# A change to a kernel

A Trainium2 kernel in Tile for eight cores. Each change is traced through the code before it is run; then its result is given, and at the end why.

## The inputs

From the reference program:

~~~python
kernel_name = 'mk_adj_resnorm_d1_adj_r2_7b90ea'
_drawn_inputs = setup_float32
def setup_float32(seed: int=0):
    np.random.seed(seed)
    _w = jnp.asarray
    def _rec_inputs():
        import jax
        import jax.numpy as jnp
        _gk = jax.random.key(0)
        x = -0.000929 + 1 * jax.random.normal(jax.random.fold_in(_gk, 1), (1354, 256), jnp.float32)
        _w = (1.0 + jnp.arange(1354, dtype=jnp.float32)) ** (-0.5)
        _w = _w / _w.mean()
        _pij = jnp.clip(0.0118168 * _w[:, None] * _w[None, :], 0.0, 1.0)
        _a = jax.random.uniform(jax.random.fold_in(_gk, 2), (1354, 1354)) < _pij
        _af = _a.astype(jnp.float32)
        _af = _af * jax.random.uniform(jax.random.fold_in(_gk, 3), (1354, 1354), jnp.float32, 0.05, 5.22011)
        adj = _af
        return (x, adj)
    x, adj = _rec_inputs()
    def _L0_gnn_setup():
        import jax, jax.numpy as jnp
        import numpy as np
        N = 1024
        HID = 256
        H = 8
        key = jax.random.key(0)
        ks = jax.random.split(key, 8)
        x = jax.random.normal(ks[0], (N, HID), dtype=jnp.float32)
        sp = jax.random.normal(ks[1], (N, N), dtype=jnp.float32)
        zero_mask = jax.random.uniform(ks[2], (N, N)) < 0.2
        spatial_encoding = jnp.where(zero_mask, 0.0, sp)
        edge_encoding = jax.random.normal(ks[3], (N, N), dtype=jnp.float32)
        s = 1.0 / np.sqrt(HID)
        Wq = jax.random.normal(ks[4], (HID, HID * H), dtype=jnp.float32) * s
        Wk = jax.random.normal(ks[5], (HID, HID * H), dtype=jnp.float32) * s
        Wv = jax.random.normal(ks[6], (HID, HID * H), dtype=jnp.float32) * s
        Wout = jax.random.normal(ks[7], (HID * H, HID), dtype=jnp.float32) * (1.0 / np.sqrt(HID * H))
        return {'x': x, 'spatial_encoding': spatial_encoding, 'edge_encoding': edge_encoding, 'Wq': Wq, 'Wk': Wk, 'Wv': Wv, 'Wout': Wout}
    _L0_gnn_all = _L0_gnn_setup()
    _L0_gnn_in = {k: v for k, v in _L0_gnn_all.items() if k in ('Wq', 'Wk', 'Wv', 'Wout')}
    del _L0_gnn_all
    return {'x': x, 'adj': adj, 'L0_gnn_Wq': _L0_gnn_in['Wq'], 'L0_gnn_Wk': _L0_gnn_in['Wk'], 'L0_gnn_Wv': _L0_gnn_in['Wv'], 'L0_gnn_Wout': _L0_gnn_in['Wout']}
def setup_float32(seed=0):
    import zlib
    import numpy as np
    out = dict(_drawn_inputs(seed))
    spreads = {}
    factors = {}
    for name, (base, spread) in spreads.items():
        noise = np.random.default_rng([zlib.crc32(name.encode()), seed]).standard_normal(out[name].shape)
        drawn = base * np.exp(spread * noise) if base else spread * noise
        out[name] = jnp.asarray(drawn.astype(out[name].dtype))
    for name, factor in factors.items():
        out[name] = (out[name] * factor).astype(out[name].dtype)
    return out
def setup_inputs():
    return {k: jnp.asarray(v).astype(jnp.bfloat16) for k, v in setup_float32(0).items()}
~~~

## The kernel

This version passes the check below.

~~~python
import concourse.bass as bass
from concourse import mybir
BF = mybir.dt.bfloat16
F32 = mybir.dt.float32
I32 = mybir.dt.int32
ALU = mybir.AluOpType
ACT = mybir.ActivationFunctionType
AX = mybir.AxisListType
ET = mybir.EngineType
N, D, H = 1354, 256, 8
GROUPS = [list(range(8))]
KP = [128] * 10 + [75]
ADJ_MAX, RL_MIN, RL_MAX = 20.0, 1e-30, 1e8
VAL_MAX = 1e5
B = 8
CHUNKS = [
    dict(nq=256, q0=0, piece=0, sub=0, group=0, t0=0),
    dict(nq=256, q0=256, piece=1, sub=0, group=0, t0=2),
    dict(nq=256, q0=512, piece=2, sub=0, group=1, t0=0),
    dict(nq=256, q0=768, piece=2, sub=1, group=2, t0=0),
    dict(nq=256, q0=1024, piece=3, sub=0, group=3, t0=0),
    dict(nq=74, q0=1280, piece=4, sub=0, group=4, t0=0),
]
OUT_GROUPS = [
    dict(nt=4, q0=0, tq=128),
    dict(nt=2, q0=512, tq=128),
    dict(nt=2, q0=768, tq=128),
    dict(nt=2, q0=1024, tq=128),
    dict(nt=1, q0=1280, tq=74),
]
POOL_SUMS = 1
LAST = 4
PIECES = [(1, 32), (1, 32), (2, 32), (1, 32), (1, 11)]
def input_shard_spec():
    return {"L0_gnn_Wout": (("core_a", "core_b", "hbm"), None)}
def kernel(tc, ins, outs):
    nc = tc.nc
    x, adj = ins["x"], ins["adj"]
    w_in = {n[1]: ins["L0_gnn_W" + n[1]] for n in ("Wq", "Wk", "Wv")}
    wout = ins["L0_gnn_Wout"]
    out = outs[0]
    with (
        tc.manual_schedule(engines={ET.PE, ET.DVE, ET.Activation, ET.Pool, ET.SP}),
        tc.sbuf_pool(name="const", bufs=1) as cp,
        tc.sbuf_pool(name="work", bufs=3) as wp,
        tc.sbuf_pool(name="prob", bufs=6) as pp,
        tc.psum_pool(name="ps_s", bufs=3) as pss,
    ):
        every_e = [cp.tile([128, 8, a, 11, w], BF, name=f"every_e{i}") for i, (a, w) in enumerate(PIECES)]
        mine_e = [cp.tile([128, a, 11, w], BF, name=f"mine_e{i}") for i, (a, w) in enumerate(PIECES)]
        send_o = [cp.tile([128, g["nt"], D], BF, name=f"send_o{i}") for i, g in enumerate(OUT_GROUPS[:LAST])]
        send_l = cp.tile([80, D], BF, name="send_l")
        recv_l = [cp.tile([128, D], BF, name=f"recv_l{t}") for t in range(5)]
        send_f = cp.tile([128, 1], F32, name="send_f")
        recv_f = cp.tile([128, 8], F32, name="recv_f")
        send_x = cp.tile([128, 11, D], BF, name="send_x")
        recv_x = cp.tile([128, 8, 11, D], BF, name="recv_x")
        recv_o = [recv_x[0:16 * g["nt"], i, 0:8, :] if i < POOL_SUMS else recv_x[:, i, 0:g["nt"], :]
                  for i, g in enumerate(OUT_GROUPS[:LAST])]
        every_y = [cp.tile([64, 8, D], BF, name=f"every_y{i}") for i in range(LAST)]
        y_sb = [cp.tile([128, D], BF, name=f"y{i}") for i in range(LAST + 1)]
        shared = [t[:] for t in every_e + recv_l + [recv_f, recv_x] + every_y]
        wt = {nm: cp.tile([128, 2, 2048], BF, name="w" + nm) for nm in "kqv"}
        wo = cp.tile([128, 2, D], BF, name="wo")
        def load_w(nm, p):
            nc.sync.dma_start(out=wt[nm][:, :, 512 * p:512 * (p + 1)],
                              in_=w_in[nm][:, 512 * p:512 * (p + 1)].rearrange("(k p) c -> p k c", p=128))
        warm = cp.tile([128, 512], BF, name="warm")
        nc.gpsimd.memset(warm[:], 0.0)
        load_w("k", 0)
        load_w("k", 1)
        pid = nc.partition_id()
        n0 = pid * 169 + pid // 4
        x_r = cp.tile([85, 2, D], BF, name="x_r")
        nc.scalar.dma_start(out=x_r[:], in_=x[bass.ds(n0, 170), :].rearrange("(a p) f -> p a f", a=2))
        nc.scalar.preload_act_table_set("natural_log_exp_and_others")
        adj_a = cp.tile([128, 1408], BF, name="adj_a")
        adj_c = cp.tile([64, 1408], BF, name="adj_c")
        load_w("k", 2)
        load_w("k", 3)
        for p in range(4):
            load_w("v", p)
        for a in range(4):
            nc.sync.dma_start(out=adj_a[32 * a:32 * a + 32, 0:N], in_=adj[bass.ds(pid * 32 + 256 * a, 32), :])
        nc.sync.dma_start(out=wo[:], in_=wout[:, :].rearrange("(k p) c -> p k c", p=128))
        for p in range(4):
            load_w("q", p)
        nc.sync.dma_start(out=adj_c[0:32, 0:N], in_=adj[bass.ds(pid * 32 + 1024, 32), :])
        nc.sync.dma_start(out=adj_c[32:43, 0:N], in_=adj[bass.ds(pid * 9 + 1280, 11), :])
        off = nc.s_assert_within(B - (pid % 4) * 2, 2, 8, skip_runtime_bounds_check_because="8 - 2 (pid % 4)")
        ident = cp.tile([128, 128], BF, name="ident")
        nc.gpsimd.memset(ident[:], 0.0)
        nc.gpsimd.affine_select(out=ident[:], in_=ident[:], compare_op=ALU.not_equal, fill=1.0,
                                base=0, pattern=[[-1, 128]], channel_multiplier=1)
        nc.gpsimd.memset(adj_a[:, N:1408], 0.0)
        nc.gpsimd.memset(adj_c[:, N:1408], 0.0)
        eps = cp.tile([128, 1], F32, name="eps")
        nc.gpsimd.memset(eps[:], 1e-5)
        minus_half = cp.tile([128, 1], F32, name="minus_half")
        nc.gpsimd.memset(minus_half[:], -0.5)
        tr = {nm: cp.tile([128, 2, 1376], BF, name="t" + nm) for nm in "kqv"}
        vp = cp.tile([128, 11, 258], BF, name="vp")
        for nm in "kq":
            nc.gpsimd.memset(tr[nm][:, :, 1360:1376], 0.0)
        nc.gpsimd.memset(vp[:, :, 256:258], 1.0)
        nc.gpsimd.memset(vp[:, 10, 0:256], 0.0)
        pick = cp.tile([128, 16], BF, name="pick")
        nc.gpsimd.memset(pick[:], 0.0)
        for r in range(8):
            nc.gpsimd.affine_select(out=pick[:], in_=pick[:], compare_op=ALU.not_equal, fill=1.0, base=-16 * r,
                                    pattern=[[-1, 16]], channel_multiplier=1)
        sel = cp.tile([128, 5, 128], BF, name="sel")
        nc.gpsimd.memset(sel[:], 0.0)
        for j in range(5):
            nc.gpsimd.tensor_copy(out=sel[:, j, 16 * j:16 * j + 16], in_=pick[:])
        x_own = [cp.tile([64, 1, D], BF, name="x_own0"), cp.tile([32, 3, D], BF, name="x_own1")]
        for j in range(2):
            nc.sync.dma_start(out=x_own[0][32 * j:32 * j + 32, 0, :], in_=x[bass.ds(pid * 32 + 256 * j, 32), :])
        nc.sync.dma_start(out=x_own[1][:], in_=x[512:1280, :].rearrange("(u r) f -> r u f", u=3)[bass.ds(pid * 32, 32)])
        x_last = cp.tile([74, D], BF, name="x_last")
        nc.gpsimd.memset(send_l[64:80], 0.0)
        ones = cp.tile([128, 1], F32, name="ones")
        nc.gpsimd.memset(ones[:], 1.0)
        nc.sync.dma_start(out=x_last[:, 0:D], in_=x[1280:1354, :])
        with tc.collective(replica_groups=GROUPS, shared_outs=shared, sems=15) as cc:
            sems = cc.sems
            SEM_E, SEM_A, SEM_Y, SEM_L, SEM_FLAG, SEM_SLOW = (0, 1, 8, 2, 2), (3, 4, 5, 6), (7, 7, 13, 9), (10, 10, 10, 11, 12), 13, 14
            waiting = {}
            def gather(dst, src, sem, pattern, whole=None, last=True):
                inc = cc.remote_dma_broadcast_einops(dst, src, remote_sem=sems[sem], **{pattern[0]: pattern[1]})
                total, into = waiting.pop(sem, (0, []))
                total, into = total + inc, into + [dst if whole is None else whole]
                if last:
                    cc.wait_inc(sems[sem], total, acquire=into)
                else:
                    waiting[sem] = total, into
            steps = []
            for ci, c in enumerate(CHUNKS):
                per = 2 if c["nq"] == 256 else 4
                for k in range(0, 11, per):
                    steps.append((ci, list(range(k, min(11, k + per)))))
            po, pts = {}, {}
            nscored = [0]
            def scores_to(count):
                while nscored[0] < min(count, len(steps)):
                    scores(*steps[nscored[0]])
                    nscored[0] += 1
            def scores(ci, ks):
                c = CHUNKS[ci]
                nq, n, kp = c["nq"], len(ks), KP[ks[-1]]
                s = pss.tile([128, n, nq], F32, name="ps_st", tag="s")
                for j, k in enumerate(ks):
                    for d in range(2):
                        nc.tensor.matmul(s[0:KP[k], j, :], lhsT=tr["k"][:, d, B + 128 * k:B + 128 * k + KP[k]],
                                         rhs=tr["q"][:, d, B + c["q0"]:B + c["q0"] + nq], start=d == 0, stop=d == 1)
                es = pp.tile([128, 512], BF, name="es")
                pt = pp.tile([128, 512], BF, name="pt")
                ev = every_e[c["piece"]][:, :, c["sub"]]
                full = n if KP[ks[-1]] == 128 else n - 1
                for j0, j1, rows in ((0, full, 128), (full, n, kp)):
                    if j0 == j1:
                        continue
                    cols = slice(j0 * nq, j1 * nq)
                    nc.scalar.activation(out=es[0:rows, cols], in_=s[0:rows, j0:j1].rearrange("p k q -> p (k q)"),
                                         func=ACT.Exp, scale=1.0 / 16)
                    v3 = lambda t: t[0:rows, cols].rearrange("p (k q) -> p k q", q=nq)
                    if nq == 256:
                        v5 = lambda v: v.rearrange("p k (t r w) -> p k r t w", t=2, w=16)
                        e5 = ev[0:rows, :, ks[j0]:ks[j0] + j1 - j0, :].rearrange("p r k (t w) -> p k r t w", t=2)
                        nc.vector.tensor_tensor(out=v5(v3(pt)), in0=v3(es).rearrange("p k (r t w) -> p k r t w", t=2, w=16),
                                                in1=e5, op=ALU.mult)
                        continue
                    e4 = ev[0:rows, :, ks[j0]:ks[j0] + j1 - j0, :].rearrange("p r k w -> p k r w")
                    parts = [(0, nq, e4)] if nq == 256 else [(0, 72, e4[:, :, :, 0:9]), (72, 74, e4[:, :, 7:8, 9:11])]
                    for a, b, e in parts:
                        split = lambda t: v3(t)[:, :, a:b].rearrange("p k (r w) -> p k r w", w=e.shape[-1])
                        nc.vector.tensor_tensor(out=split(pt), in0=split(es), in1=e, op=ALU.mult)
                pts[ci, ks[0]] = pt
            amax = cp.tile([128, 3], F32, name="amax")
            nc.vector.memset(amax[:], 0.0)
            HALF = 704
            asum = cp.tile([128, 1], F32, name="asum")
            def largest(j, a, rows, first=0):
                nc.vector.tensor_reduce(out=amax[0:rows, j:j + 1], in_=a[0:rows, first:N], axis=AX.X, op=ALU.max,
                                        apply_absolute_value=True)
            def find_keys():
                nc.vector.tensor_reduce(out=amax[:, 0:1], in_=adj_a[:, 0:HALF], axis=AX.X, op=ALU.max, apply_absolute_value=True)
                nc.scalar.activation(out=send_x[:].rearrange("p t f -> p (t f)")[:, 0:N - HALF], in_=adj_a[:, HALF:N], func=ACT.Abs,
                                     accum_out=asum[:])
            def mark_empty(j, a, rows):
                largest(j, a, rows)
                nc.vector.tensor_scalar(out=a[0:rows, N:N + 1], in0=amax[0:rows, j:j + 1], scalar1=0.0, scalar2=None,
                                        op0=ALU.is_equal)
            def prepare(adj_t, i, a=0):
                na, w = PIECES[i]
                j = (0, 0, 1, 0, 1)[i] + a
                src = adj_t[:, :, 32 * j:32 * j + w]
                ee = wp.tile([128, 11, 32], BF, name="ee")
                nc.scalar.activation(out=ee[:, :, 0:w], in_=src, func=ACT.Exp, scale=2.0)
                nc.vector.scalar_tensor_tensor(out=mine_e[i][:, a], in0=src, scalar=0.0, in1=ee[:, :, 0:w],
                                               op0=ALU.not_equal, op1=ALU.mult)
                if a == na - 1:
                    gather(every_e[i][:], mine_e[i][:], SEM_E[i], ("repeat", "R p a k w -> S p R a k w"), last=i != 3)
            with (
                tc.psum_pool(name="ps_a", bufs=1) as psa,
                tc.psum_pool(name="ps_p", bufs=3) as psp,
            ):
                wps = psp.tile([128, 512], F32, name="ps_proj")
                def keep_warm(n, cols):
                    for _ in range(n):
                        nc.tensor.matmul(wps[:, 0:cols], lhsT=warm[:, 0:128], rhs=warm[:, 0:cols], start=True, stop=True)
                keep_warm(15, 256)
                xt = cp.tile([128, 2, 170], BF, name="xt")
                ps_x = pss.tile([128, 2, 2, 86], BF, name="ps_x", tag="s")
                for d in range(2):
                    for a in range(2):
                        nc.tensor.transpose(out=ps_x[:, d, a, 0:85], in_=x_r[:, a, 128 * d:128 * (d + 1)],
                                            identity=ident[0:85, 0:85])
                keep_warm(2, 256)
                nc.vector.tensor_copy(out=xt[:].rearrange("p d (a n) -> p d a n", a=2), in_=ps_x[:, :, :, 0:85])
                nbuf = [0]
                def pbuf():
                    nbuf[0] += 1
                    if nbuf[0] % 2:
                        return psp.tile([128, 2, 256], F32, name="ps_proj")
                    return pss.tile([128, 2, 256], F32, name="ps_proj_s", tag="s")
                def evac(eng, dst, src):
                    if eng == "a":
                        nc.scalar.copy(out=dst, in_=src)
                    else:
                        nc.vector.tensor_copy(out=dst, in_=src)
                def project(nm, p, engs):
                    for d in range(2):
                        ps = pbuf()
                        for c in range(2):
                            col = (2 * p + c) * 256 + 128 * d
                            for kk in range(2):
                                nc.tensor.matmul(ps[:, c, 0:170], lhsT=wt[nm][:, kk, col:col + 128],
                                                 rhs=xt[:, kk, :], start=kk == 0, stop=kk == 1)
                        dst = tr[nm][:, d, bass.ds(off, 1360)].rearrange("p (n c) -> p c n", c=8)[:, 2 * p:2 * p + 2, :]
                        evac(engs[d], dst, ps[:, :, 0:170])
                ps_a = psa.tile([128, 11, 128], BF, name="ps_a")
                def flip_a(k):
                    nc.tensor.transpose(out=ps_a[:, k, :], in_=adj_a[:, 128 * k:128 * (k + 1)], identity=ident[:])
                def fold_out(ks):
                    for k in ks:
                        kv = min(128, N - 128 * k)
                        ps = pbuf()
                        for d in range(2):
                            nc.tensor.matmul(ps[0:kv, 0, :], lhsT=tr["v"][:, d, B + 128 * k:B + 128 * k + kv], rhs=wo[:, d, :],
                                             start=d == 0, stop=d == 1)
                        evac("ad"[k % 2], vp[0:kv, k, 0:256], ps[0:kv, 0, :])
                for p in range(4):
                    project("k", p, "ad")
                nc.gpsimd.memset(tr["k"][:, :, B + N:B + N + 1], 0.0)
                for p in range(4):
                    project("v", p, "ad")
                find_keys()
                for k in range(10):
                    flip_a(k)
                fold_out(range(0, 2))
                nc.vector.tensor_scalar(out=adj_a[:, N:N + 1], in0=amax[:, 0:1], scalar1=asum[:], scalar2=0.0, op0=ALU.add,
                                        op1=ALU.is_equal)
                fold_out(range(2, 6))
                flip_a(10)
                fold_out(range(6, 8))
                prepare(ps_a, 0)
                project("q", 0, "ad")
                project("q", 1, "ad")
                adj_t = send_x[:].rearrange("p t f -> p (t f)")[:, 0:1056].rearrange("p (k w) -> p k w", k=11)
                nc.scalar.copy(out=adj_t, in_=ps_a[:, :, 32:128])
                project("q", 2, "ad")
                project("q", 3, "ad")
                fold_out(range(8, 11))
                scores_to(3)
            with (
                tc.psum_pool(name="ps_o", bufs=4, reuse_waits="tile") as pso,
                tc.psum_pool(name="ps_r", bufs=1, reuse_waits="tile") as psr,
            ):
                def values(ci, ks):
                    c = CHUNKS[ci]
                    g = OUT_GROUPS[c["group"]]
                    nq, tq = c["nq"], g["tq"]
                    pt = pts.pop((ci, ks[0]))
                    if ks[0] == 0:
                        po[ci] = [pso.tile([128, 512], F32, name="ps_ot") for t in range(nq // tq)]
                    for j, k in enumerate(ks):
                        for t, o in enumerate(po[ci]):
                            nc.tensor.matmul(o[0:tq, 0:257], lhsT=pt[0:KP[k], j * nq + tq * t:j * nq + tq * (t + 1)],
                                             rhs=vp[0:KP[k], k, 0:257], start=k == 0, stop=k == 10)
                rl = cp.tile([128, 11], F32, name="rl")
                nc.gpsimd.memset(rl[:], 1.0)
                def in_range(dst, src):
                    nc.vector.tensor_scalar(out=dst, in0=src, scalar1=RL_MIN, scalar2=None, op0=ALU.is_ge)
                    nc.vector.scalar_tensor_tensor(out=dst, in0=src, scalar=RL_MAX, in1=dst, op0=ALU.is_le, op1=ALU.mult)
                safe = cp.tile([128, 27], F32, name="safe")
                vmax = cp.tile([128, 13], F32, name="vmax")
                nc.gpsimd.memset(vmax[:], 0.0)
                def largest_value(j, v):
                    nc.vector.tensor_reduce(out=vmax[0:v.shape[0], j:j + 1], in_=v, axis=AX.X, op=ALU.max,
                                            apply_absolute_value=True)
                def inputs_safe():
                    nc.vector.tensor_scalar(out=safe[:, 11:14], in0=amax[:], scalar1=ADJ_MAX, scalar2=None, op0=ALU.is_le)
                    nc.vector.tensor_scalar(out=safe[:, 14:27], in0=vmax[:], scalar1=VAL_MAX, scalar2=None, op0=ALU.is_le)
                def share_unsafe():
                    in_range(safe[:, 0:11], rl[:])
                    least = cp.tile([128, 1], F32, name="least")
                    nc.vector.tensor_reduce(out=least[:], in_=safe[:], axis=AX.X, op=ALU.min)
                    nc.vector.tensor_scalar(out=send_f[:], in0=least[:], scalar1=0.0, scalar2=None, op0=ALU.is_equal)
                    gather(recv_f[:], send_f[:], SEM_FLAG, ("repeat", "R p f -> S p (R f)"))
                def normalise(ci):
                    c = CHUNKS[ci]
                    gi = c["group"]
                    g = OUT_GROUPS[gi]
                    tq = g["tq"]
                    for t, o in enumerate(po.pop(ci)):
                        col = c["q0"] // 128 + t
                        rc = rl[0:tq, col:col + 1]
                        nc.vector.reciprocal(out=rc, in_=o[0:tq, 256:257])
                        dst = send_o[gi][0:tq, c["t0"] + t, :] if gi < LAST else send_l[0:74]
                        if t % 2 or gi == LAST:
                            nc.vector.tensor_scalar(out=dst, in0=o[0:tq, 0:256], scalar1=rc, scalar2=None, op0=ALU.mult)
                        else:
                            nc.scalar.activation(out=dst, in_=o[0:tq, 0:256], func=ACT.Copy, scale=rc)
                    if ci + 1 < len(CHUNKS) and CHUNKS[ci + 1]["group"] == gi:
                        return
                    if gi < POOL_SUMS:
                        for t in range(g["nt"]):
                            gather(recv_o[gi][16 * t:16 * t + 16], send_o[gi][:, t], SEM_A[gi],
                                   ("rearrange", "R (S p) f -> S p R f"), whole=recv_o[gi], last=t == g["nt"] - 1)
                    elif gi < LAST:
                        gather(recv_o[gi], send_o[gi][:], SEM_A[gi], ("rearrange", "R (S p) t f -> S (R p) t f"))
                    else:
                        for t in range(5):
                            gather(recv_l[t][:], send_l[16 * t:16 * t + 16], SEM_L[t],
                                   ("repeat", "R p f -> S (R p) f"), last=t >= 2)
                def layernorm(gi, r, rows, on_act=False, on_pool=False):
                    st = wp.tile([128, 6], F32, name="st")
                    mv = wp.tile([128, 2], F32, name="mv")
                    rs = wp.tile([128, 1], F32, name="rs")
                    def stats():
                        nc.vector.bn_stats(out=st[0:rows], in_=r[0:rows, 0:256])
                        nc.vector.bn_aggr(out=mv[0:rows], in_=st[0:rows])
                    def rstd():
                        if on_act:
                            nc.scalar.activation(out=rs[0:rows], in_=mv[0:rows, 1:2], func=ACT.Abs_reciprocal_sqrt,
                                                 bias=eps[0:rows])
                            return
                        if on_pool:
                            nc.gpsimd.tensor_scalar(out=rs[0:rows], in0=mv[0:rows, 1:2], scalar1=1e-5, scalar2=None, op0=ALU.add)
                            nc.gpsimd.tensor_tensor(out=rs[0:rows], in0=rs[0:rows], in1=minus_half[0:rows], op=ALU.pow)
                            return
                        nc.scalar.activation(out=rs[0:rows], in_=mv[0:rows, 1:2], func=ACT.Ln, bias=eps[0:rows])
                        nc.scalar.activation(out=rs[0:rows], in_=rs[0:rows], func=ACT.Exp, scale=-0.5)
                    def scale():
                        nc.vector.tensor_scalar(out=y_sb[gi][0:rows], in0=r[0:rows, 0:256], scalar1=mv[0:rows, 0:1],
                                                scalar2=rs[0:rows], op0=ALU.subtract, op1=ALU.mult)
                    return [stats, rstd, scale]
                def complete(gi):
                    g = OUT_GROUPS[gi]
                    rows = 16 * g["nt"]
                    r = psr.tile([128, 512], F32, name="ps_rt") if gi >= POOL_SUMS else None
                    own = x_own[0][:, 0, :] if gi == 0 else x_own[1][:, gi - 1, :]
                    last = gi == LAST - 1
                    total = r if last else wp.tile([64, D], F32, name="total")
                    def add_head(h):
                        nc.gpsimd.tensor_tensor(out=total[0:rows], in0=own if h == 0 else total[0:rows],
                                                in1=recv_o[gi][:, h, :], op=ALU.add)
                    def add():
                        if last:
                            nc.tensor.matmul(r[:, 0:D], lhsT=ident[0:32, :], rhs=own, start=True, stop=False)
                        for t in range(g["nt"]):
                            nc.tensor.matmul(r[:, 0:D], lhsT=sel[:, t, :], rhs=recv_o[gi][:, t, :],
                                             start=t == 0 and not last, stop=t == g["nt"] - 1)
                    def residual():
                        if POOL_SUMS <= gi < LAST - 1:
                            nc.vector.tensor_tensor(out=total[0:rows], in0=r[0:rows, 0:D], in1=own, op=ALU.add)
                        stats()
                    def share():
                        gather(every_y[gi][0:rows], y_sb[gi][0:rows], SEM_Y[gi], ("repeat", "R p f -> S p R f"),
                               whole=every_y[gi][:], last=gi in (1, 3))
                        for g in ((), (0, 1), (), (3,))[gi]:
                            store(g)
                    stats, rstd, scale = layernorm(gi, total, rows, on_act=last, on_pool=not last)
                    if gi == 2:
                        return [add, lambda: (residual(), rstd()), scale, share]
                    adds = [add] if gi >= POOL_SUMS else [lambda h=h: add_head(h) for h in range(8)]
                    return adds + [residual, rstd, lambda: (scale(), share())]
                def store(gi):
                    g = OUT_GROUPS[gi]
                    for c in range(g["nt"] // 2):
                        q0 = g["q0"] + 256 * c
                        nc.sync.dma_start(out=out[q0:q0 + 256, :].rearrange("(r p) f -> p r f", p=32),
                                          in_=every_y[gi][32 * c:32 * c + 32, :, :])
                todo = {}
                def flip_c():
                    ps_c = psr.tile([128, 11, 64], BF, name="ps_rt")
                    for k in range(11):
                        nc.tensor.transpose(out=ps_c[:, k, 0:43], in_=adj_c[0:43, 128 * k:128 * (k + 1)],
                                            identity=ident[0:43, 0:43])
                    todo[9] = [lambda: prepare(ps_c, 3)]
                    todo[11] = [lambda: prepare(ps_c, 4)]
                todo[0] = [lambda: prepare(adj_t, 1)]
                todo[1] = [lambda: prepare(adj_t, 2, 0)]
                todo[2] = [lambda: prepare(adj_t, 2, 1)]
                todo[3] = [lambda: largest(2, adj_a, 128, HALF)]
                todo[4] = [lambda: mark_empty(1, adj_c, 43)]
                todo[7] = [flip_c]
                for j, v in enumerate([vp[:, k, 0:D] for k in range(11)] + [x_own[1][:, 2, :], x_last[:]]):
                    todo.setdefault(12 + j, []).append(lambda j=j, v=v: largest_value(j, v))
                todo[25] = [inputs_safe]
                for i, (ci, ks) in enumerate(steps):
                    for f in todo.pop(i, []):
                        f()
                    scores_to(i + 4)
                    values(ci, ks)
                    if ks[-1] == 10:
                        normalise(ci)
                        if ci in (1, 2, 3):
                            stages = complete(ci - 1)
                            if ci == 3:
                                share_2 = stages.pop()
                                todo[i + 5], todo[i + 7] = stages[0:2], stages[2:]
                                continue
                            for j, f in enumerate(stages):
                                todo.setdefault(i + ((2, 2, 3, 4, 5, 6, 6, 7, 9, 10, 10) if ci <= POOL_SUMS else (4, 4, 5, 6))[j], []).append(f)
                nc.scalar.preload_act_table_set("abs_reciprocal_sqrt_and_small")
                share_2()
                share_unsafe()
                store(2)
                r3 = pss.tile([128, 512], F32, name="ps_r3", tag="s")
                nc.tensor.matmul(r3[0:74, 0:D], lhsT=ident[0:74, 0:74], rhs=x_last[:], start=True, stop=False)
                add, stats, rstd, share = complete(LAST - 1)
                idle = pso.tile([128, 512], F32, name="ps_ot")
                for _ in range(6):
                    nc.tensor.matmul(idle[:, 0:256], lhsT=ident[:], rhs=warm[:, 0:256], start=True, stop=True)
                for f in (add, stats, rstd, share):
                    f()
                for _ in range(4):
                    nc.tensor.matmul(idle[:, 0:256], lhsT=ident[:], rhs=warm[:, 0:256], start=True, stop=True)
                for t in range(5):
                    nc.tensor.matmul(r3[0:74, 0:D], lhsT=sel[:, t, 0:74], rhs=recv_l[t][:], start=False, stop=t == 4)
                stats, rstd, scale = layernorm(LAST, r3, 74, on_act=True)
                stats()
                rstd()
                ps_f = pso.tile([128, 512], F32, name="ps_ot")
                nc.tensor.matmul(ps_f[0:1, 0:8], lhsT=ones[:], rhs=recv_f[:], start=True, stop=True)
                scale()
                nc.scalar.dma_start(out=out[1280:1354, :], in_=y_sb[LAST][0:74])
                total = wp.tile([1, 1], F32, name="total")
                nc.vector.tensor_reduce(out=total[:], in_=ps_f[0:1, 0:8], axis=AX.X, op=ALU.add)
                unsafe = wp.tile([1, 1], I32, name="unsafe")
                nc.vector.tensor_scalar(out=unsafe[:], in0=total[:], scalar1=0.0, scalar2=None, op0=ALU.is_gt)
                flag = nc.values_load(unsafe[:], min_val=0, max_val=1)
            with (
                tc.If(flag > 0),
                tc.sbuf_pool(name="slow", bufs=1) as sp,
                tc.psum_pool(name="ps_row", bufs=1) as psl,
                tc.psum_pool(name="ps_tp", bufs=1) as pst,
            ):
                nc.scalar.preload_act_table_set("natural_log_exp_and_others")
                def first_row(t):
                    return nc.s_assert_within(t * 128 - (t // 10) * 54, 0, 1226,
                                              skip_runtime_bounds_check_because="128 t for t < 10, 1226 for t = 10")
                with tc.For_i(0, 11, 1) as t:
                    r0 = first_row(t)
                    a_t = sp.tile([128, N], BF, name="a_t")
                    nc.sync.dma_start(out=a_t[:], in_=adj[bass.ds(r0, 128), :])
                    q_t = sp.tile([128, 2, 128], BF, name="q_t")
                    nc.vector.tensor_copy(out=q_t[:], in_=tr["q"][:, :, B:B + N][:, :, bass.ds(r0, 128)])
                    s = psl.tile([128, 3, 512], F32, name="ps_row_t")
                    for j in range(3):
                        n = min(512, N - 512 * j)
                        for d in range(2):
                            nc.tensor.matmul(s[:, j, 0:n], lhsT=q_t[:, d, :], rhs=tr["k"][:, d, B + 512 * j:B + 512 * j + n],
                                             start=d == 0, stop=d == 1)
                    nz = wt["v"][:, 1, 0:N]
                    nc.vector.tensor_scalar(out=nz, in0=a_t[:], scalar1=0.0, scalar2=None, op0=ALU.not_equal)
                    sc = sp.tile([128, N], F32, name="sc")
                    nc.vector.tensor_scalar(out=sc[:], in0=a_t[:], scalar1=2.0, scalar2=None, op0=ALU.mult)
                    for j in range(3):
                        n = min(512, N - 512 * j)
                        row = sc[:, 512 * j:512 * j + n]
                        nc.vector.scalar_tensor_tensor(out=row, in0=s[:, j, 0:n], scalar=1.0 / 16, in1=row, op0=ALU.mult,
                                                       op1=ALU.add)
                    nc.vector.tensor_tensor(out=sc[:], in0=sc[:], in1=nz, op=ALU.mult)
                    pen = sp.tile([128, N], F32, name="pen")
                    nc.vector.tensor_scalar(out=pen[:], in0=nz, scalar1=1.0, scalar2=1e6, op0=ALU.subtract, op1=ALU.mult)
                    nc.vector.tensor_tensor(out=sc[:], in0=sc[:], in1=pen[:], op=ALU.add)
                    m = sp.tile([128, 1], F32, name="m")
                    nc.vector.tensor_reduce(out=m[:], in_=sc[:], axis=AX.X, op=ALU.max)
                    nc.vector.tensor_scalar(out=m[:], in0=m[:], scalar1=-1.0, scalar2=None, op0=ALU.mult)
                    l = sp.tile([128, 1], F32, name="l")
                    nc.scalar.activation(out=sc[:], in_=sc[:], func=ACT.Exp, bias=m[:], accum_out=l[:])
                    nc.vector.tensor_tensor(out=a_t[:], in0=sc[:], in1=nz, op=ALU.mult)
                    tp = pst.tile([128, 11, 128], BF, name="ps_tp_t")
                    pt = wt["q"][:, 0, 0:1408].rearrange("p (k q) -> p k q", k=11)
                    for k in range(11):
                        kv = min(128, N - 128 * k)
                        nc.tensor.transpose(out=tp[0:kv, k, :], in_=a_t[:, 128 * k:128 * k + kv], identity=ident[:])
                    nc.vector.tensor_copy(out=pt[:, 0:10], in_=tp[:, 0:10])
                    nc.vector.tensor_copy(out=pt[0:74, 10], in_=tp[0:74, 10])
                    o = pss.tile([128, 512], F32, name="ps_ox", tag="s")
                    for k in range(11):
                        kv = min(128, N - 128 * k)
                        nc.tensor.matmul(o[:, 0:D], lhsT=pt[0:kv, k, :], rhs=vp[0:kv, k, 0:D], start=k == 0, stop=k == 10)
                    nc.vector.reciprocal(out=l[:], in_=l[:])
                    nc.vector.tensor_scalar(out=send_x[:, bass.ds(t, 1), :].rearrange("p a f -> p (a f)"), in0=o[:, 0:D],
                                            scalar1=l[:], scalar2=None, op0=ALU.mult)
                gather(recv_x[:], send_x[:], SEM_SLOW, ("repeat", "R p t f -> S p R t f"))
                with tc.For_i(0, 11, 1) as t:
                    r0 = first_row(t)
                    x_t = sp.tile([128, D], BF, name="x_t")
                    nc.sync.dma_start(out=x_t[:], in_=x[bass.ds(r0, 128), :])
                    heads = wt["v"][:, 0, :].rearrange("p (r f) -> p r f", r=8)
                    nc.vector.tensor_copy(out=heads, in_=recv_x[:, :, bass.ds(t, 1), :].rearrange("p r a f -> p r (a f)"))
                    o = pss.tile([128, 512], F32, name="ps_ox", tag="s")
                    nc.tensor.matmul(o[:, 0:D], lhsT=ident[:], rhs=x_t[:], start=True, stop=False)
                    for r in range(8):
                        nc.tensor.matmul(o[:, 0:D], lhsT=ident[:], rhs=heads[:, r, :], start=False, stop=r == 7)
                    for f in layernorm(LAST, o, 128):
                        f()
                    nc.sync.dma_start(out=out[bass.ds(r0, 128), :], in_=y_sb[LAST][:])
~~~

## The check

Each version is built for the chip and then run in the instruction-level simulator with its race detector on. The run must end, and the outputs must be finite and agree with the reference within bounds. A version can fail by a data race, a semaphore race, a deadlock, NaN or inf, wrong values, a read of memory that it has not written, or a refusal by the build. The simulator fills memory that was never written with NaN and refuses most reads of bytes that still belong to an earlier tile. Tile gives a tile its slot at its first write; tiles of one tag take their slots in the order in which the code first writes them, while other ready work may be reordered; a deadlock over slots is found when the kernel is built.

## Change 1, to the kernel above

~~~diff
--- before.py
+++ after.py
@@ -11,7 +11,7 @@
 GROUPS = [list(range(8))]
 KP = [128] * 10 + [75]
 ADJ_MAX, RL_MIN, RL_MAX = 20.0, 1e-30, 1e8
-VAL_MAX = 1e5
+VAR_MAX = 1e12
 B = 8
 CHUNKS = [
     dict(nq=256, q0=0, piece=0, sub=0, group=0, t0=0),
@@ -57,8 +57,9 @@
         recv_x = cp.tile([128, 8, 11, D], BF, name="recv_x")
         recv_o = [recv_x[0:16 * g["nt"], i, 0:8, :] if i < POOL_SUMS else recv_x[:, i, 0:g["nt"], :]
                   for i, g in enumerate(OUT_GROUPS[:LAST])]
-        every_y = [cp.tile([64, 8, D], BF, name=f"every_y{i}") for i in range(LAST)]
-        y_sb = [cp.tile([128, D], BF, name=f"y{i}") for i in range(LAST + 1)]
+        width = [D + 2 * (i == LAST - 1) for i in range(LAST + 1)]
+        every_y = [cp.tile([64, 8, width[i]], BF, name=f"every_y{i}") for i in range(LAST)]
+        y_sb = [cp.tile([128, width[i]], BF, name=f"y{i}") for i in range(LAST + 1)]
         shared = [t[:] for t in every_e + recv_l + [recv_f, recv_x] + every_y]
         wt = {nm: cp.tile([128, 2, 2048], BF, name="w" + nm) for nm in "kqv"}
         wo = cp.tile([128, 2, D], BF, name="wo")
@@ -293,15 +294,9 @@
                 def in_range(dst, src):
                     nc.vector.tensor_scalar(out=dst, in0=src, scalar1=RL_MIN, scalar2=None, op0=ALU.is_ge)
                     nc.vector.scalar_tensor_tensor(out=dst, in0=src, scalar=RL_MAX, in1=dst, op0=ALU.is_le, op1=ALU.mult)
-                safe = cp.tile([128, 27], F32, name="safe")
-                vmax = cp.tile([128, 13], F32, name="vmax")
-                nc.gpsimd.memset(vmax[:], 0.0)
-                def largest_value(j, v):
-                    nc.vector.tensor_reduce(out=vmax[0:v.shape[0], j:j + 1], in_=v, axis=AX.X, op=ALU.max,
-                                            apply_absolute_value=True)
+                safe = cp.tile([128, 14], F32, name="safe")
                 def inputs_safe():
                     nc.vector.tensor_scalar(out=safe[:, 11:14], in0=amax[:], scalar1=ADJ_MAX, scalar2=None, op0=ALU.is_le)
-                    nc.vector.tensor_scalar(out=safe[:, 14:27], in0=vmax[:], scalar1=VAL_MAX, scalar2=None, op0=ALU.is_le)
                 def share_unsafe():
                     in_range(safe[:, 0:11], rl[:])
                     least = cp.tile([128, 1], F32, name="least")
@@ -334,13 +329,15 @@
                         for t in range(5):
                             gather(recv_l[t][:], send_l[16 * t:16 * t + 16], SEM_L[t],
                                    ("repeat", "R p f -> S (R p) f"), last=t >= 2)
-                def layernorm(gi, r, rows, on_act=False, on_pool=False):
+                def layernorm(gi, r, rows, on_act=False, on_pool=False, wide=None):
                     st = wp.tile([128, 6], F32, name="st")
                     mv = wp.tile([128, 2], F32, name="mv")
                     rs = wp.tile([128, 1], F32, name="rs")
                     def stats():
                         nc.vector.bn_stats(out=st[0:rows], in_=r[0:rows, 0:256])
                         nc.vector.bn_aggr(out=mv[0:rows], in_=st[0:rows])
+                        if wide is not None:
+                            nc.vector.tensor_scalar(out=wide, in0=mv[0:rows, 1:2], scalar1=VAR_MAX, scalar2=None, op0=ALU.is_gt)
                     def rstd():
                         if on_act:
                             nc.scalar.activation(out=rs[0:rows], in_=mv[0:rows, 1:2], func=ACT.Abs_reciprocal_sqrt,
@@ -353,7 +350,7 @@
                         nc.scalar.activation(out=rs[0:rows], in_=mv[0:rows, 1:2], func=ACT.Ln, bias=eps[0:rows])
                         nc.scalar.activation(out=rs[0:rows], in_=rs[0:rows], func=ACT.Exp, scale=-0.5)
                     def scale():
-                        nc.vector.tensor_scalar(out=y_sb[gi][0:rows], in0=r[0:rows, 0:256], scalar1=mv[0:rows, 0:1],
+                        nc.vector.tensor_scalar(out=y_sb[gi][0:rows, 0:D], in0=r[0:rows, 0:256], scalar1=mv[0:rows, 0:1],
                                                 scalar2=rs[0:rows], op0=ALU.subtract, op1=ALU.mult)
                     return [stats, rstd, scale]
                 def complete(gi):
@@ -381,7 +378,8 @@
                                whole=every_y[gi][:], last=gi in (1, 3))
                         for g in ((), (0, 1), (), (3,))[gi]:
                             store(g)
-                    stats, rstd, scale = layernorm(gi, total, rows, on_act=last, on_pool=not last)
+                    stats, rstd, scale = layernorm(gi, total, rows, on_act=last, on_pool=not last,
+                                                   wide=y_sb[gi][0:rows, D:D + 1] if last else None)
                     if gi == 2:
                         return [add, lambda: (residual(), rstd()), scale, share]
                     adds = [add] if gi >= POOL_SUMS else [lambda h=h: add_head(h) for h in range(8)]
@@ -391,7 +389,7 @@
                     for c in range(g["nt"] // 2):
                         q0 = g["q0"] + 256 * c
                         nc.sync.dma_start(out=out[q0:q0 + 256, :].rearrange("(r p) f -> p r f", p=32),
-                                          in_=every_y[gi][32 * c:32 * c + 32, :, :])
+                                          in_=every_y[gi][32 * c:32 * c + 32, :, 0:D])
                 todo = {}
                 def flip_c():
                     ps_c = psr.tile([128, 11, 64], BF, name="ps_rt")
@@ -406,8 +404,6 @@
                 todo[3] = [lambda: largest(2, adj_a, 128, HALF)]
                 todo[4] = [lambda: mark_empty(1, adj_c, 43)]
                 todo[7] = [flip_c]
-                for j, v in enumerate([vp[:, k, 0:D] for k in range(11)] + [x_own[1][:, 2, :], x_last[:]]):
-                    todo.setdefault(12 + j, []).append(lambda j=j, v=v: largest_value(j, v))
                 todo[25] = [inputs_safe]
                 for i, (ci, ks) in enumerate(steps):
                     for f in todo.pop(i, []):
@@ -440,15 +436,19 @@
                     nc.tensor.matmul(idle[:, 0:256], lhsT=ident[:], rhs=warm[:, 0:256], start=True, stop=True)
                 for t in range(5):
                     nc.tensor.matmul(r3[0:74, 0:D], lhsT=sel[:, t, 0:74], rhs=recv_l[t][:], start=False, stop=t == 4)
-                stats, rstd, scale = layernorm(LAST, r3, 74, on_act=True)
+                wide_l = cp.tile([74, 1], BF, name="wide_l")
+                stats, rstd, scale = layernorm(LAST, r3, 74, on_act=True, wide=wide_l[:])
                 stats()
                 rstd()
                 ps_f = pso.tile([128, 512], F32, name="ps_ot")
                 nc.tensor.matmul(ps_f[0:1, 0:8], lhsT=ones[:], rhs=recv_f[:], start=True, stop=True)
+                ones_b = vp[:, 0, 256:257]
+                nc.tensor.matmul(ps_f[0:1, 8:9], lhsT=ones_b[0:74], rhs=wide_l[:], start=True, stop=True)
+                nc.tensor.matmul(ps_f[0:1, 9:17], lhsT=ones_b[0:32], rhs=every_y[LAST - 1][0:32, :, D], start=True, stop=True)
                 scale()
                 nc.scalar.dma_start(out=out[1280:1354, :], in_=y_sb[LAST][0:74])
                 total = wp.tile([1, 1], F32, name="total")
-                nc.vector.tensor_reduce(out=total[:], in_=ps_f[0:1, 0:8], axis=AX.X, op=ALU.add)
+                nc.vector.tensor_reduce(out=total[:], in_=ps_f[0:1, 0:17], axis=AX.X, op=ALU.add)
                 unsafe = wp.tile([1, 1], I32, name="unsafe")
                 nc.vector.tensor_scalar(out=unsafe[:], in0=total[:], scalar1=0.0, scalar2=None, op0=ALU.is_gt)
                 flag = nc.values_load(unsafe[:], min_val=0, max_val=1)
~~~

### Trace

1. Diff by hunk.
 - `VAL_MAX = 1e5` becomes `VAR_MAX = 1e12`.
 - `width` is added. `every_y[i]` and `y_sb[i]` take a free size of `width[i]`.
 - `safe` shrinks from 27 to 14 columns. `vmax`, `largest_value` and their compare go.
 - `layernorm` gains `wide`, with one extra DVE `tensor_scalar` in `stats`.
 - `scale` writes `y_sb[gi][0:rows, 0:D]` instead of the whole row.
 - `complete` passes `wide=y_sb[gi][0:rows, D:D + 1]` for group 3.
 - `store` reads `0:D`.
 - The 13 `largest_value` entries leave `todo[12]` to `todo[24]`.
 - The tail adds `wide_l` and two matmuls into `ps_f` columns 8 and 9:17. The reduce widens to 0:17.

2. Widths. `width = [D + 2 * (i == LAST - 1) for i in range(LAST + 1)]` with `LAST = 4` gives 256, 256, 256, 258, 256. Only `every_y[3]` is [64, 8, 258] and `y_sb[3]` is [128, 258]. The growth is 8·2·2 = 32 bytes plus 4 bytes per partition, before padding, and `vmax` and part of `safe` go. Space is not a concern.

3. `safe`. `in_range(safe[:, 0:11], rl[:])` writes 0 to 10, and `inputs_safe` writes 11 to 13 from `amax[:]`, three columns. The `least` reduce reads `safe[:]`, 14 columns, all written: `todo[25]` runs before `share_unsafe`, since the steps number 5·6 + 3 = 33. No stale column remains.

4. Do the removed entries break `todo`? The chunks end at steps 5, 11, 17, 23, 29 and 32. For ci=1 at i=11, `complete(0)` returns 8 + 3 = 11 stages, placed at 13 to 21. For ci=2 at i=17 the four go to 21, 21, 22, 23. For ci=3 at i=23, `todo[28]` and `todo[30]` are assigned, and neither held an entry. `setdefault` creates missing lists. The removed reductions read `vp`, `x_own[1]` and `x_last`; their remaining readers are Pool, PE and DVE operations on those same tiles, each with its own dependency on the producer. No later line used `vmax`.

5. The guard's meaning. With `VAR_MAX` at 1e12 and the drawn inputs, weights scaled by 1/16 and unit-normal x, variances stay far below the limit. The flag therefore stays zero unless the new columns hold something else. `is_gt` yields 0.0 or 1.0, exact in bf16.

6. Group 3 on each core: who writes `y_sb[3]` before it is sent? `rows = 16 * 2 = 32`. `stats` writes `wide`, that is `y_sb[3][0:32, 256:257]`. `scale` writes `y_sb[3][0:32, 0:256]`. Then `share` issues `gather(every_y[gi][0:rows], y_sb[gi][0:rows], ...)`, whose source slice is [32, 258], columns 0 to 257. Column 257 is left over. Is there a memset of `y_sb`? The only printed lines that write it are `scale` and the new `wide`. The slow path stores through `y_sb[LAST]`, which is index 4, a different tile of width 256. So column 257 of rows 0 to 31 is never written, on every core and every schedule.

7. Does something exempt that column? The broadcast pattern `"R p f -> S p R f"` takes f as the whole 258. The destination `every_y[3][0:32]` is [32, 8, 258], so the shapes match and the build has no reason from them to trim. The receiving side never uses column 257: `store(3)` reads `0:D`, and the new matmul reads index `D` = 256. So the stray values would not reach `out`. But the send itself is a read: 32 rows of two bytes each are fetched from SBUF where only the NaN fill lies, and the check names a read of memory not written as a failure. Contrast `send_l`: rows 74 to 79 are sent too, and `nc.gpsimd.memset(send_l[64:80], 0.0)` covers them before `normalise` writes `send_l[0:74]`. The old `y_sb[3]`, width 256, was filled completely by `scale` over the rows sent. The other groups still are. The suspicion stands.

8. The new matmuls. `ones_b = vp[:, 0, 256:257]` is bf16 and was set by `nc.gpsimd.memset(vp[:, :, 256:258], 1.0)`; `fold_out` writes only 0:256, so the ones survive. `wide_l` is [74, 1], written in full by `stats`. `ones_b[0:74]` against `wide_l[:]` contracts 74 rows into [1, 1]. `every_y[3][0:32, :, D]` is 8 elements at a step of 258, giving [1, 8] into 9:17. Dtypes pair bf16 with bf16; the fp32 `ones` stays with `recv_f`.

9. Three `start=True` writes in one bank of `ps_f`. Does the second wipe the first? As the Trainium skill's PSUM page has it, the first matmul of a group clears the written bits of the bank, not the data. Each group here is a single matmul on its own columns, so 0:8, 8:9 and 9:17 all keep their results. The reduce covers exactly 0:17, all written.

10. Order of the `every_y[3]` read. `share` for gi=3 has `last=gi in (1, 3)` true, so `cc.wait_inc(sems[9], total, acquire=[every_y[3][:]])` precedes the PE read in code, and Tile ties that read to the acquired tile. PE waits there for all eight cores' group 3, yet each core sends it before reaching this point, so no cycle forms.

11. `tensor_scalar` for `wide` reads fp32 `mv` in SBUF and writes bf16 in SBUF, legal on DVE. It follows `bn_aggr` on the same queue; Tile places the semaphore. The later `scale` writes disjoint columns.

12. Weighing. Arithmetic, PSUM use, ordering and space close. The one open fault is step 6: column 257 of `y_sb[3]` is sent with no writer, in `share` of group 3, certain on every schedule. It should be met as a read of unwritten memory. The remaining doubt is that nothing consumes the column afterwards, so a simulator that lets a transfer carry the fill through would end with correct outputs; flagging it as NaN on the way is less likely.

Verdict before the run: it reads memory that it has not written, or goes out of bounds (chance of passing: 24 in 100).

### Result

The version read memory that it had not written, or went out of bounds.

~~~text
concourse.bass_interp.WorkerFailure: Worker process crashed during simulation: 2 (exit code 1), 7 (exit code 1), 8 (exit code 1)
Worker 2 raised RuntimeError: Attempt to read data for sbuf tensor y3_139 (id: 37) accessed memory that's partially uninitialized
(The other workers' errors are in this exception's `raised`, and on stderr.)
~~~

## Why change 1 failed

Another version passed the same check. Against the failing version:

~~~diff
--- before.py
+++ after.py
@@ -81,8 +81,7 @@
         load_w("k", 3)
         for p in range(4):
             load_w("v", p)
-        for a in range(4):
-            nc.sync.dma_start(out=adj_a[32 * a:32 * a + 32, 0:N], in_=adj[bass.ds(pid * 32 + 256 * a, 32), :])
+        nc.sync.dma_start(out=adj_a[:, 0:N], in_=adj[0:1024, :].rearrange("(a s r) f -> s a r f", s=8, r=32)[bass.ds(pid, 1)])
         nc.sync.dma_start(out=wo[:], in_=wout[:, :].rearrange("(k p) c -> p k c", p=128))
         for p in range(4):
             load_w("q", p)
@@ -115,11 +114,11 @@
         for j in range(5):
             nc.gpsimd.tensor_copy(out=sel[:, j, 16 * j:16 * j + 16], in_=pick[:])
         x_own = [cp.tile([64, 1, D], BF, name="x_own0"), cp.tile([32, 3, D], BF, name="x_own1")]
-        for j in range(2):
-            nc.sync.dma_start(out=x_own[0][32 * j:32 * j + 32, 0, :], in_=x[bass.ds(pid * 32 + 256 * j, 32), :])
+        nc.sync.dma_start(out=x_own[0][:, 0, :], in_=x[0:512, :].rearrange("(a s r) f -> s a r f", s=8, r=32)[bass.ds(pid, 1)])
         nc.sync.dma_start(out=x_own[1][:], in_=x[512:1280, :].rearrange("(u r) f -> r u f", u=3)[bass.ds(pid * 32, 32)])
         x_last = cp.tile([74, D], BF, name="x_last")
         nc.gpsimd.memset(send_l[64:80], 0.0)
+        nc.gpsimd.memset(y_sb[LAST - 1][:, D:D + 2], 0.0)
         ones = cp.tile([128, 1], F32, name="ones")
         nc.gpsimd.memset(ones[:], 1.0)
         nc.sync.dma_start(out=x_last[:, 0:D], in_=x[1280:1354, :])
~~~

The message names `y3_139`, which is `y_sb[3]`. The change makes it [128, 258], since `width` adds 2 for index `LAST - 1`. Two lines write the 32 rows that group 3 sends: `wide=y_sb[gi][0:rows, D:D + 1]` fills column 256, and `scale` fills `y_sb[gi][0:rows, 0:D]`, columns 0 to 255. Column 257 has no writer. `share` then calls `gather(every_y[gi][0:rows], y_sb[gi][0:rows], ...)`, whose source covers all 258 columns, so the send reads 32 unwritten two-byte elements: "partially uninitialized". The rule comes from the check and the message: most reads of bytes never written are refused, this send's among them. Before the change the tile was 256 wide and `scale` filled every sent row.

The repair is `nc.gpsimd.memset(y_sb[LAST - 1][:, D:D + 2], 0.0)`. It gives column 257 a writer; column 256 is later overwritten by `wide`. The read of unwritten bytes is really gone, though those bytes never reached a result.

On a chip (not run) the code indicates no harm from this fault: stale bytes would land in column 257 of `every_y[3]`, while `store` takes `0:D` and the new matmul reads only column `D`. Only the checker objects.

The trace in hindsight. The forecast was right. Step 6 decided it by listing the writers of `y_sb[3]` and finding column 257 left over, and step 7 correctly compared this with the padded rows of `send_l`. Two asides are false. Step 4 counts Pool among the remaining readers of `vp`, `x_own[1]` and `x_last`: only PE and DVE read them, since `add_head` on Pool runs for group 0 alone and takes `x_own[0]`; nothing follows from that slip. Step 5 says "weights scaled by 1/16". That holds for Wq, Wk and Wv; Wout is scaled by 1/sqrt(2048), about 1/45. The guard's conclusion stands. Step 12's doubt, a simulator that lets the fill through, is settled: the read itself was refused. The message prints workers 2, 7 and 8 only; step 6's every-core claim rests on the code, which is the same on each core.

To carry over. When a tile that is sent whole gains columns, list the writers of every added column over the rows sent, including padding that no receiver reads.
